# A change to a kernel

A Trainium2 kernel in raw Bass. Each change is traced through the code before it is run; then its result is given, and at the end why.

## The inputs

From the reference program:

~~~python
kernel_name = 'mk_early_fusion_d1_tok_img256_r4_17954a'
~~~

The reference program's inputs, by name, type and shape:

~~~text
x: float32 [16, 3, 224, 224]
txt: float32 [16, 512, 64]
L0_tok_W: float32 [64, 768]
L0_tok_b: float32 [64]
L0_attn_W_qkv: float32 [64, 192]
L0_attn_b_qkv: float32 [192]
L0_attn_W_out: float32 [64, 64]
L0_attn_b_out: float32 [64]
L0_ffn_hl_w: float32 [4, 16, 64]
L0_ffn_hl_b: float32 [4, 16]
L0_ffn_wq: float32 [4, 4, 16, 16]
L0_ffn_wk: float32 [4, 16, 16]
L0_ffn_wv: float32 [4, 16, 16]
L0_ffn_gate_w: float32 [4, 4, 64]
L0_ffn_gate_b: float32 [4, 4]
L0_ffn_ln_g: float32 [16]
L0_ffn_ln_b: float32 [16]
L0_ffn_fc1_w: float32 [16, 16]
L0_ffn_fc1_b: float32 [16]
L0_ffn_fc2_w: float32 [16, 16]
L0_ffn_fc2_b: float32 [16]
L0_ffn_fnorm_g: float32 [16]
L0_ffn_fnorm_b: float32 [16]
L0_ffn_fgate_w: float32 [4, 64]
~~~

## The kernel

This version passes the check below. Parts that the changes do not touch are left out, as marked.

~~~python
import numpy as np
from contextlib import ExitStack
import concourse.bass as bass
from concourse import mybir
from concourse.alu_op_type import AluOpType as ALU
ACT = mybir.ActivationFunctionType
AX = mybir.AxisListType
F32 = mybir.dt.float32
BF16 = mybir.dt.bfloat16
U8 = mybir.dt.uint8
P = 128
BATCH, CHANNELS, IMAGE, PATCH = 16, 3, 224, 16
GRID = IMAGE // PATCH
PATCHES = GRID * GRID
TEXT = 512
E = 64
SEQ = PATCHES + TEXT
TILES = -(-SEQ // P)
TAIL = SEQ - (TILES - 1) * P
PADDED = TILES * P
HEADS, EXPERTS, D = 4, 4, 16
PAIR = 2
PAIRS = BATCH // PAIR
KCHUNKS = CHANNELS * PATCH * PATCH // P
# ... lines 25 to 32 left out
RAWC = EXPERTS * (D + 1)
SELC = RAWC + EXPERTS * EXPERTS
def columns(parts):
    at, n = {}, 0
    for name, w in parts:
        at[name] = (n, n + w)
# ... lines 39 to 45 left out
def packed(columns_of, total, parts):
    w = np.zeros((P, total), np.float32)
    for name, row, block in parts:
        lo, hi = columns_of[name]
# ... lines 50 to 112 left out
UNITS = len(UNITS_S)
assert UNITS == len(UNITS_M) == 22
SLOTS = HEADS * UNITS
PIECES = ((12, 0, 0, BANK),
          (12, 0, BANK, SEQ),
          (18, 1, P, BANK),
          (18, 1, BANK, SEQ),
          (24, 2, 256, BANK),
          (24, 2, BANK, SEQ),
          (24, 3, 3 * P, BANK),
          (24, 3, BANK, SEQ),
          (27, 4, BANK, SEQ),
          (27, 5, 5 * P, SEQ))
LAST_UNIT = [max(u for u, x in enumerate(UNITS_S) if x[0] == j) for j in range(TILES)]
Q_PARTS, K_PARTS = (1, 1, 2, 2, 1, 3), (1, 2, 1, 2, 3, 1)
PARTS = len(Q_PARTS)
KDIM = PARTS * D
MROWS = 3
MASK_LAG, OT_AT, SEL_AT = 1, 27, 35
MAX_STEPS = (
# ... lines 133 to 144 stand in the diff
         for step in steps}
def query_tile(i):
    return (0, TAIL) if i == 0 else (TAIL + (i - 1) * P, P)
def rows(tile):
    return P if tile < TILES - 1 else TAIL
def build(nc, a, out):
    ctx = ExitStack()
    with ctx:
        signals = {}
        def S(name):
            if name not in signals:
                signals[name] = ctx.enter_context(nc.semaphore(name))
            return signals[name]
        def sb(name, shape, dt=F32, stack=ctx):
            return stack.enter_context(nc.sbuf_tensor(name, shape, dt))
# ... lines 160 to 173 left out
        GB = part3("gb").rearrange("p (n e) -> p n e", n=HEADS)
        LNG, LNB, FNG, FNB = (part3(name).rearrange("p (n d) -> p n d", n=HEADS) for name in ("lng", "lnb", "fng", "fnb"))
        NEG_HALF = sb("NEG_HALF", [P, HEADS * TILES])[:, :]
        PS = ctx.enter_context(nc.psum_tensor("PS", [P, 8, BANK], F32))
# ... lines 178 to 182 left out
        X = sb("X", [P, 2, PAIR, KCHUNKS, PATCHES], stack=first)
# ... lines 184 to 195 left out
        XNT = sb("XNT", [P, PADDED], stack=first)
        K2T = sb("K2T", [P, PADDED], stack=first)
        K2N = sb("K2N", [P, TILES, P + 1], stack=first)
        Q2T = sb("Q2T", [P, 2, PADDED], stack=first)
        Q4T = sb("Q4T", [P, PADDED], stack=first)
# ... lines 201 to 205 left out
        TMP = sb("TMP", [P, TILES, PAIR, E], stack=first)
        ST = sb("ST", [P, 9, TILES * PAIR], stack=first)
        (SUM, VAR, STD, RSTD, K2SE, RK, NQ, QLEN, FQ) = (ST[:, n, :] for n in range(9))
        EPS = sb("EPS", [P, 1], stack=first)
        SN = sb("SN", [P, 4], stack=first)
        first.close()
# ... lines 212 to 223 stand in the diff
        FMT = sb("FMT", [E, PADDED], BF16)
        HXT = sb("HXT", [P, PADDED])
        S4 = sb("S4", [P, 6, HEADS * TILES, EXPERTS])
        QA = [sb(f"QA{p}", [P, HEADS * EXPERTS, SEQ], BF16) for p in range(2)]
        KA = [sb(f"KA{p}", [P, HEADS, SEQ], BF16) for p in range(2)]
        MT = [sb(f"MT{p}", [P, HEADS, SEQ], U8) for p in range(2)]
        VA = [sb(f"VA{p}", [P, TILES, HEADS, 32]) for p in range(2)]
        XFT = [sb(f"XFT{p}", [P, PADDED]) for p in range(2)]
        Q1 = sb("Q1", [P, 2, SEQ], BF16)
        Q2 = sb("Q2", [P, 2, SEQ], BF16)
        Q3 = sb("Q3", [P, 2, SEQ], BF16)
        QR = sb("QR", [P, SEQ])
        K1 = sb("K1", [E, SEQ], BF16)
        K2B = sb("K2B", [E, SEQ], BF16)
        K3 = sb("K3", [E, SEQ], BF16)
        MK = sb("MK", [P, SEQ], U8)
        NM = sb("NM", [P, TILES, HEADS * EXPERTS])
        NP = sb("NP", [P, 2, HEADS * EXPERTS])
        NR = sb("NR", [P, TILES, 8])
        NB = sb("NB", [P, 2, TILES, 3, 8], BF16)
        NT = [sb(f"NT{h}", [24, SEQ], BF16) for h in range(2)]
        AC = sb("AC", [P, TILES, E])
        AS = sb("AS", [P, TILES, E])
        AN = sb("AN", [P, TILES, E])
        FOT = FXT[0:E, :]
        RD, LG, EG, W4 = (S4[:, n, :, :] for n in range(4))
        FL, FE = (S4[:, n, 0:TILES, :] for n in (4, 5))
        S1 = sb("S1", [P, 20, HEADS * TILES])
        def it_static(it):
            return it if isinstance(it, int) else None
        def schedule(eng, iteration, its=range(-1, BATCH + 1), slots=None):
            def run(it, p):
                t = it_static(it)
                known = t is not None
                iteration(it, p,
                          C=not known or 0 <= t < BATCH,
                          M=not known or 0 <= t + 1 < BATCH,
# ... lines 261 to 271 left out
        def apart(eng):
            eng.sem_inc(S("apart"), 1)
        def done(eng, step, times):
            group, steps = STEPS[step]
            eng.wait_ge(S(group), (times - 1) * len(steps) + steps.index(step) + 1)
        def at_least(eng, name, value):
            if isinstance(value, int) and value <= 0:
                return
            if name in STEPS:
                done(eng, name, value)
            else:
                eng.wait_ge(S(name), value)
        def halves(width):
            return ((0, width // 2), (width // 2, width))
        S_BANKS, M_BANKS, PV_BANK, MISC = (0, 1), (2, 3, 4), 5, 7
        def ring_bank(banks, p, slot):
            return banks[(slot + (p if SLOTS % len(banks) else 0)) % len(banks)]
        def bank_left(banks, it, p, slot):
            ring = len(banks)
            if slot >= ring:
                return it * SLOTS + slot - ring + 1
            last = max(x for x in range(SLOTS) if ring_bank(banks, 1 - p, x) == ring_bank(banks, p, slot))
            return (it - 1) * SLOTS + last + 1
        def first_out(it):
            return isinstance(it, int) and it == 1
        PROJ_HALF = (2, 0, 1)
        OUT_LAG, NORM_LAG = 0, 8
        PROJ_AT = (22, 27, 39, 42, 65, 73)
        V_AT, TURN_AT, RESID_AT = (3, 5), (18, 20), 21
# ... lines 301 to 307 stand in the diff
        TB = TILES * PAIR
        def pair(i):
            return H[:, i * PAIR:(i + 1) * PAIR, :, :].rearrange("p b t e -> p t b e")
        def pair_rows(i):
            return H[:, i * PAIR:(i + 1) * PAIR, :, :].rearrange("p b t e -> p (b t) e")
        def two_banks(bank, width=PADDED):
            return PS[:, bank:bank + 2, :].rearrange("p a n -> p (a n)")[:, 0:width]
        def per_token(x, width=E):
            return x.rearrange("p (t b o) -> p t b o", b=PAIR, o=1).broadcast_to((P, TILES, PAIR, width))
        def per_batch(x):
            return x.rearrange("p (b t o) -> p b t o", b=PAIR, o=1).broadcast_to((P, PAIR, TILES, E))
        def t2_part(lo, hi):
            return PS[:, 4:6, 0:TILES // 2 * (P + 2)].rearrange("p a (t n) -> p a t n", n=P + 2)[:, :, :, lo:hi]
# ... lines 321 to 324 left out
        def _(sp):
            sp.dma_start(W1S[:, :], a["w1"]).then_inc(S("w1_in"), 16)
            def patches(i):
                if i >= 2:
                    sp.wait_ge(S("tok_psum"), i - 1)
                sp.dma_start(X[:, i % 2, :, :, :], a["x"][i, :, :, :, :]).then_inc(S(f"x_in{i}"), 16)
# ... lines 331 to 341 left out
            def parts_in(b, p, half, first):
                h8, n2 = half * 8, half * 2
                sp.wait_ge(S("q3"), 6 * b + 2 * half + 4)
                if not first:
                    sp.wait_ge(S("scores"), (b - 2) * SLOTS + (half + 1) * SLOTS // 2)
# ... lines 347 to 355 left out
            def iteration(it, p, C, M, A, D1, prev_a, first):
# ... lines 357 to 360 left out
                if prev_a:
                    sp.wait_ge(S("cleared"), 7)
                    sp.wait_ge(S("pads"), 2 * (it + 1) + 2)
                    if not first:
                        sp.wait_ge(S("ot"), HEADS * it)
                    for e in range(EXPERTS):
                        sp.dma_start(MT[1 - p][32 * e:32 * e + D, :, :], MK[E:2 * E, :]).then_inc(S("pads_in"), 16)
# ... lines 368 to 371 left out
                if D1:
# ... lines 373 to 377 left out
                    sp.dma_start(o[:, SEQ - TAIL:SEQ, :].rearrange("o p e -> (o p) e"), OUT[0:TAIL, TILES - 1, :]
# ... lines 379 to 382 left out
        def _(pool):
            clears = [(XFT[0][E:P, :], 0.0), (XFT[0][E:E + 1, :], 1.0), (XFT[1][E:P, :], 0.0), (XFT[1][E:E + 1, :], 1.0), (NM[:, :, :], 0.0),
                      (MT[0][:, :, :], 1), (MT[1][:, :, :], 1), (QA[1][KDIM:P, :, :], 0.0), (OT[:, :], 1.0), (FXT[E:P, :], 0.0),
                      (FXT[E:E + 1, :], 1.0), (HXT[E:P, :], 0.0), (HXT[E:E + 1, :], 1.0)]
# ... lines 387 to 391 left out
            def iteration(it, p, C, M, A, D1, prev_a, first, slots=range(SLOTS)):
                def mask(b, n, j):
                    r = rows(j)
                    units = [u for u, x in enumerate(UNITS_S) if x[0] == j and x[1] == j * P]
                    pool.wait_ge(S("exped"), b * SLOTS + n * UNITS + max(units) + 1)
                    apart(pool)
# ... lines 398 to 404 stand in the diff
                            done(pool, "a_var", b + 1)
                            apart(pool)
                            pool.tensor_scalar(S1[:, 2, 0:TILES], S1[:, 1, 0:TILES], 1.0 / E, LN_EPS, ALU.mult, ALU.add
                                               ).then_inc(S("a_eps"), 1)
                            pool.wait_ge(S("a_eps"), b + 1)
                            pool.tensor_tensor(S1[:, 3, 0:TILES], S1[:, 2, 0:TILES], NEG_HALF[:, 0:TILES], ALU.pow
                                               ).then_inc(S("a_rstd"), 1)
# ... lines 412 to 417 stand in the diff
                                lo, hi = halves(SEQ)[c]
                                if half < 2:
                                    src, mid, low = QR[:, lo:hi], Q2[:, half, lo:hi], Q3[:, half, lo:hi]
                                else:
                                    src, mid, low = QR[0:E, lo:hi], K2B[:, lo:hi], K3[:, lo:hi]
                                pool.wait_ge(S("q_rest"), 6 * b + idx + 1)
                                apart(pool)
                                pool.tensor_scalar(mid, src, 1.0, 0.0, ALU.mult, ALU.add).then_inc(S("q2"), 1)
                                pool.wait_ge(S("q2"), 6 * b + idx + 1)
                                pool.tensor_tensor(low, src, mid, ALU.subtract).then_inc(S("q3"), 1)
                                if half == 2:
                                    pool.wait_ge(S("q3"), 6 * b + idx + 1)
                    if D1:
                        b = it - 1
# ... lines 432 to 438 stand in the diff
                            if slot == DEN_AT + 9 + n:
                                done(pool, "mix_w", b + 1)
                                k6 = slice(n * TILES, (n + 1) * TILES)
                                pool.tensor_tensor(MIXP[:, k6, :, :].rearrange("p k d e -> p k e d"),
# ... lines 443 to 448 stand in the diff
                                apart(pool)
                                pool.tensor_scalar(S1[:, v, :], S1[:, v - 1, :], 1.0 / D, INNER_EPS, ALU.mult, ALU.add
                                                   ).then_inc(S(f"{name}_eps"), 1)
                                pool.wait_ge(S(f"{name}_eps"), b + 1)
                                pool.tensor_tensor(S1[:, v + 1, :], S1[:, v, :], NEG_HALF, ALU.pow).then_inc(S(f"{name}_rstd"), 1)
                        if slot == SLOTS - 1:
                            done(pool, "fgate", b + 1)
                            if not first_out(it):
                                pool.wait_ge(S("out_dma"), 32 * b)
                            pool.tensor_tensor(OUT[:, :, :].rearrange("p t (n d) -> p (t n) d", n=HEADS),
                                               FO[:, :, :, :].rearrange("p t n d -> p (t n) d"),
                                               FE.rearrange("p t (n o) -> p (t n) o", o=1).broadcast_to((P, HEADS * TILES, D)),
                                               ALU.mult).then_inc(S("out_gated"), 1)
                            pool.wait_ge(S("out_gated"), b + 1)
                            pool.tensor_tensor(OUT[:, :, :], OUT[:, :, :], H[:, bass.ds(b, 1), :, :].rearrange("p o t e -> p (o t) e"),
                                               ALU.add).then_inc(S("out_made"), 1)
                    for n in range(-1, HEADS):
                        for j in range(TILES):
                            if slot == n * UNITS + LAST_UNIT[j] + MASK_LAG:
                                if n >= 0 and C:
# ... lines 469 to 478 left out
            for step in range(STEPS_FROM, PAIRS + 1):
                nx, back = step + 1, step - 1
                if 0 <= nx < PAIRS:
                    pool.wait_ge(S("rstd"), nx + 1)
                    at_least(pool, "gt_psum", nx - 1)
                    pool.tensor_tensor(XN[:, nx % 2, :, :].rearrange("p t (b e) -> p b t e", b=PAIR),
                                       XC[:, :, :].rearrange("p (b t) e -> p b t e", b=PAIR), per_batch(RSTD),
                                       ALU.mult).then_inc(S("xn"), 1)
                    pool.wait_ge(S("w_bvo"), 1)
                    pool.tensor_tensor(pair(nx), pair(nx),
                                       BVO[:, :].rearrange("p (t b e) -> p t b e", t=1, b=1).broadcast_to((P, TILES, PAIR, E)),
                                       ALU.add).then_inc(S("h_bias"), 1)
                early(pool, iteration, step, 0)
                if 0 <= back:
                    pool.wait_ge(S("t2"), 2 * (back + 1))
                    pool.wait_ge(S("h_vo"), back + 1)
                    pool.tensor_tensor(pair(back), pair(back), TMP[:, :, :, :], ALU.add).then_inc(S("h2_done"), 1)
# ... lines 496 to 499 left out
        def _(act):
            def iteration(it, p, C, M, A, D1, prev_a, first, slots=range(SLOTS)):
                def exponentials(slot):
                    n, u = divmod(slot, UNITS)
                    j, lo, w, e0, ne = UNITS_S[u]
                    count = it * SLOTS + slot
                    r = rows(j)
                    act.wait_ge(S("scores"), count + 1)
# ... lines 508 to 512 left out
                def raw(b, n):
# ... lines 514 to 516 left out
                    act.copy(RAW[:, n, :, :], PS[:, 7, 0:TILES * SELC].rearrange("p (t c) -> p t c", t=TILES)).then_inc(S("raw"), 1)
                def maxima(b, half):
                    act.wait_ge(S("max_psum"), 2 * b + half + 1)
                    at_least(act, f"max_in{half}", 16 * b)
                    act.copy(NT[half][:, :], PS[0:24, 7, 0:SEQ // 2].bitcast(BF16)).then_inc(S("max_sbuf"), 1)
                for slot in slots:
# ... lines 523 to 533 left out
                    if A:
                        b = it + 2
                        if slot == 4:
                            done(act, "a_centred", b + 1)
                            act.activation(AS[:, :, :], AC[:, :, :], ACT.Square).then_inc(S("a_squared"), 1)
                        for c, at in enumerate(TURN_AT):
                            if slot == at + OUT_LAG:
                                lo, hi = halves(PADDED)[c]
                                act.wait_ge(S("xft_psum"), 2 * b + c + 1)
                                act.copy(XFT[p][0:E, lo:hi], PS[0:E, 7, 0:hi - lo]).then_inc(S("xft"), 1)
                        if slot == RESID_AT + OUT_LAG and known_first_heads(b):
                            act.wait_ge(S("resid_psum"), b + 1)
                            act.copy(R[:, b, :, :], PS[:, MISC, 0:TILES * D].rearrange("p (t d) -> p t d", t=TILES)).then_inc(S("resid"), 1)
                        for idx, at in enumerate(PROJ_AT):
                            if slot == at + OUT_LAG:
                                half, c = PROJ_HALF[idx // 2], idx % 2
                                lo, hi = halves(SEQ)[c]
                                act.wait_ge(S("proj"), 6 * b + idx + 1)
                                at_least(act, "q3", 6 * b + idx - 1)
                                if half == 0:
                                    act.wait_ge(S("pads"), 2 * b + c + 1)
                                act.copy(QR[:, lo:hi], PS[:, MISC, 0:hi - lo]).then_inc(S("q_out"), 1)
                            if slot == at + OUT_LAG + 1:
                                half, c = PROJ_HALF[idx // 2], idx % 2
                                lo, hi = halves(SEQ)[c]
                                if c == 0 and half < 2:
                                    at_least(act, f"q_in{half}", 16 * PARTS * b)
                                if c == 0 and half == 2:
                                    at_least(act, "k_in0", 16 * PARTS * b)
                                    at_least(act, "k_in1", 16 * PARTS * b)
                                dst, src = (Q1[:, half, lo:hi], QR[:, lo:hi]) if half < 2 else (K1[:, lo:hi], QR[0:E, lo:hi])
                                act.wait_ge(S("q_out"), 6 * b + idx + 1)
                                act.copy(dst, src).then_inc(S("q1"), 1)
                    if M:
                        for c, at in enumerate(V_AT):
                            if slot == at + OUT_LAG:
# ... lines 570 to 574 left out
                                         ).then_inc(S("va"), 1)
                    if D1:
                        b = it - 1
                        if slot == DEN_AT + 5:
                            done(act, "gate_sub", b + 1)
                            act.activation(EG, LG, ACT.Exp).then_inc(S("gate_exp"), 1)
# ... lines 581 to 587 stand in the diff
                                lo, hi = halves(PADDED)[c]
                                act.wait_ge(S("fxt_psum"), 2 * b + c + 1)
                                act.copy(FXT[0:E, lo:hi], PS[0:E, 7, 0:hi - lo]).then_inc(S("fxt"), 1)
                        for c, at in enumerate(FO_AT):
                            if slot == at + OUT_LAG:
                                lo, hi = halves(PADDED)[c]
                                act.wait_ge(S("fot_psum"), 2 * b + c + 1)
                                act.copy(FOT[:, lo:hi], PS[0:E, 7, 0:hi - lo]).then_inc(S("fot"), 1)
                        if slot == FG_AT + 2:
                            done(act, "fg_sub", b + 1)
# ... lines 598 to 600 left out
            act.dma_start(W3S[:, :], a["w3"]).then_inc(S("w3_in"), 16)
            for step in range(STEPS_FROM, PAIRS + 1):
                tk, nx, mid, back = step + 2, step + 1, step, step - 1
# ... lines 604 to 612 left out
                if 0 <= nx < PAIRS:
                    act.wait_ge(S("centred"), nx + 1)
                    at_least(act, "var", nx)
                    act.activation(SQ[:, :, :], XC[:, :, :], ACT.Square).then_inc(S("squared"), 1)
# ... lines 617 to 624 left out
                if MID:
# ... lines 626 to 628 left out
                    act.activation(K2T[:, :], two_banks(2), ACT.Square, bias=BKQ[:, 0:1]).then_inc(S("k2t"), 1)
# ... lines 630 to 634 left out
                if BACK:
                    act.wait_ge(S("k_len2"), back + 1)
                    at_least(act, "k_scale", back)
                    act.activation(SN[:, 1:2], SN[:, 0:1], ACT.Sqrt, scale=float(SEQ)).then_inc(S("k_len"), 1)
# ... lines 639 to 645 left out
                if MID:
                    act.wait_ge(S("q_psum"), mid + 1)
                    at_least(act, "t2_psum", mid - 1)
                    act.activation(Q2T[:, mid % 2, :], two_banks(2), ACT.Square, bias=BKQ[:, 1:2]).then_inc(S("q2t"), 1)
                    act.wait_ge(S("q2t"), mid + 1)
                    at_least(act, "q4s_psum", mid)
                    act.activation(Q4T[:, :], Q2T[:, mid % 2, :], ACT.Square).then_inc(S("q4t"), 1)
                if tk < PAIRS:
# ... lines 654 to 657 left out
                    b = slice(tk * PAIR, (tk + 1) * PAIR)
# ... lines 659 to 661 left out
                early(act, iteration, step, 1)
# ... lines 663 to 665 left out
        def _(dve):
            def stage(ins, name):
                ins.then_inc(S(STEPS[name][0] if name in STEPS else name), 1)
            def iteration(it, p, C, M, A, D1, prev_a, first, slots=range(SLOTS)):
                def maximum(b, slot):
                    n, u = divmod(slot, UNITS)
                    i, lo, w, e0, ne = UNITS_M[u]
                    r = query_tile(i)[1]
                    heads = slice(n * EXPERTS + e0, n * EXPERTS + e0 + ne)
                    dst = NM[0:r, i, heads] if lo == 0 else NP[0:r, i - (TILES - 2), heads]
# ... lines 676 to 700 stand in the diff
                    at_least(dve, "raw_psum", b * HEADS + n)
                    stage(dve.tensor_tensor(OT[:, 0:SEQ], PS[:, PV_BANK:PV_BANK + 2, :].rearrange("p a w -> p (a w)")[:, 0:SEQ],
                                            MT[q][:, n, :], ALU.mult), "ot")
                def inner_norm(name, b, slot, at, src, v, gain, bias, dst):
                    k24 = HEADS * TILES
                    s1 = lambda x: S1[:, x, :].rearrange("p (k o) -> p k o", o=1).broadcast_to((P, k24, D))
# ... lines 707 to 721 stand in the diff
                    if slot == at + NORM_LAG + 1:
                        done(dve, f"{name}_norm", b + 1)
                        stage(dve.tensor_tensor(YC[:, :, :], YC[:, :, :], gain[:, 0:1, :].broadcast_to((P, k24, D)), ALU.mult), f"{name}_gain")
                    if slot == at + NORM_LAG + 2:
                        done(dve, f"{name}_gain", b + 1)
                        stage(dve.tensor_tensor(dst, YC[:, :, :] if name == "z" else YC[:, :, :].rearrange("p (n t) d -> p n t d", n=HEADS),
                                                bias[:, 0:1, :].broadcast_to((P, k24, D)) if name == "z" else
                                                bias[:, 0:1, :].rearrange("p o (t d) -> p o t d", t=1).broadcast_to((P, HEADS, TILES, D)),
                                                ALU.add), f"{name}_out")
                for slot in slots:
                    if M:
# ... lines 733 to 742 stand in the diff
                        if C and slot == OT_AT + n * UNITS:
                            sums(it, n, p)
                    if A:
                        b = it + 2
                        h = H[:, bass.ds(b, 1), :, :].rearrange("p o t e -> p (o t) e")
                        s1 = lambda x: S1[:, x, 0:TILES].rearrange("p (t o) -> p t o", o=1).broadcast_to((P, TILES, E))
                        if slot == 1:
# ... lines 750 to 761 stand in the diff
                        if slot == 9:
                            dve.wait_ge(S("a_rstd"), b + 1)
                            stage(dve.tensor_tensor(AN[:, :, :], AC[:, :, :], s1(3), ALU.mult), "a_norm")
                        for idx, at in enumerate(PROJ_AT):
                            if slot == at + OUT_LAG + 2:
                                half, c = PROJ_HALF[idx // 2], idx % 2
                                lo, hi = halves(SEQ)[c]
                                r = P if half < 2 else E
# ... lines 770 to 780 stand in the diff
                        bc4 = lambda x: S1[:, x, :].rearrange("p (k o) -> p k o", o=1).broadcast_to((P, k24, EXPERTS))
                        if slot == DEN_AT:
                            dve.wait_ge(S("raw"), HEADS * (b + 1))
# ... lines 784 to 797 stand in the diff
                            stage(dve.tensor_tensor(LG, LG, bc4(17), ALU.subtract), "gate_sub")
                        if slot == DEN_AT + 6:
                            dve.wait_ge(S("gate_exp"), b + 1)
                            stage(dve.reduce_sum(S1[:, 18, :], EG, AX.X), "gate_sum")
                        if slot == DEN_AT + 6:
                            stage(dve.tensor_tensor(W4, EG, RD, ALU.mult), "gate_den")
                        if slot == DEN_AT + 7:
                            done(dve, "gate_sum", b + 1)
                            stage(dve.reciprocal(S1[:, 19, :], S1[:, 18, :]), "gate_rec")
                        if slot == DEN_AT + 8:
                            done(dve, "gate_rec", b + 1)
                            done(dve, "gate_den", b + 1)
                            stage(dve.tensor_tensor(W4, W4, bc4(19), ALU.mult), "mix_w")
                        if slot == MIX_AT:
                            dve.wait_ge(S("mixed"), HEADS * (b + 1))
                            stage(dve.reduce_sum(Y[:, :, :], MIXP[:, :, :, :], AX.X), "mixture")
                        if slot == MIX_AT + 1:
                            done(dve, "mixture", b + 1)
# ... lines 816 to 829 stand in the diff
                                dve.wait_ge(S("fc1_psum"), 2 * b + c + 1)
                                dve.wait_ge(S("fxt_mask"), 2 * b + c + 1)
                                stage(dve.scalar_tensor_tensor(HXT[0:E, lo:hi], PS[0:E, MISC, 0:hi - lo], 0.0, FMT[:, lo:hi],
# ... lines 833 to 841 stand in the diff
                        inner_norm("z", b, slot, Z_AT, Y[:, :, :], 12, FNG, FNB, FO[:, :, :, :].rearrange("p t n d -> p (t n) d"))
                        bf = lambda x: S1[:, x, 0:TILES].rearrange("p (t o) -> p t o", o=1).broadcast_to((P, TILES, HEADS))
                        if slot == FG_AT + 1:
                            dve.wait_ge(S("fg_psum"), b + 1)
                            stage(dve.tensor_copy(FL, PS[:, MISC, 0:TILES * HEADS].rearrange("p (t n) -> p t n", n=HEADS)), "fg_logits")
                        if slot == FG_AT + 1:
                            done(dve, "fg_logits", b + 1)
                            stage(dve.reduce_max(S1[:, 14, 0:TILES], FL, AX.X), "fg_max")
                        if slot == FG_AT + 1:
                            done(dve, "fg_max", b + 1)
                            stage(dve.tensor_tensor(FL, FL, bf(14), ALU.subtract), "fg_sub")
                        if slot == SLOTS - 1:
                            dve.wait_ge(S("fg_exp"), b + 1)
                            stage(dve.reduce_sum(S1[:, 14, 0:TILES], FE, AX.X), "fg_sum")
                        if slot == SLOTS - 1:
                            done(dve, "fg_sum", b + 1)
                            stage(dve.reciprocal(S1[:, 15, 0:TILES], S1[:, 14, 0:TILES]), "fg_rec")
                        if slot == SLOTS - 1:
                            done(dve, "fg_rec", b + 1)
# ... lines 861 to 863 left out
            def attention_weights():
# ... lines 865 to 867 left out
                dve.reduce_sum(CM[:, :], wkq, AX.X).then_inc(S("w_mean"), 1)
                dve.wait_ge(S("w_mean"), 1)
                dve.tensor_scalar(CM[:, :], CM[:, :], 1.0 / E, None, ALU.mult).then_inc(S("w_mean"), 1)
# ... lines 871 to 884 left out
                dve.tensor_tensor(BVO[:, :], BVW[:, :], part2("bout"), ALU.add).then_inc(S("w_bvo"), 1)
            def main_weights():
# ... lines 887 to 889 left out
                dve.wait_ge(S("w3_in"), 16)
# ... lines 891 to 894 left out
                for half in range(2):
                    dve.tensor_scalar(WQ[0:E + 1, half, :].rearrange("p (o h) -> p h o", o=D),
                                      PS[0:E + 1, 0, half * P:(half + 1) * P].rearrange("p (h o) -> p h o", o=D),
                                      float(D) ** 0.5, None, ALU.mult).then_inc(S("w_main"), 1)
# ... lines 899 to 901 left out
                dve.tensor_copy(WV[0:E + 1, :, 0:D], PS[0:E + 1, 0, 320:384].rearrange("p (n d) -> p n d", n=HEADS)).then_inc(S("w_main"), 1)
                dve.memset(WV[E:E + 1, :, D:D + 1], 1.0).then_inc(S("w_main"), 1)
# ... lines 904 to 980 left out
        def _(pe):
            last_taken = [None, 0]
            def iteration(it, p, C, M, A, D1, prev_a, first, slots=range(SLOTS)):
# ... lines 984 to 1018 left out
                def weighted_sums(b, n, q, piece):
                    _, j, lo, hi = PIECES[piece]
# ... lines 1021 to 1046 left out
                def turn_maxima(b, half):
# ... lines 1048 to 1054 left out
                    mm.then_inc(S("max_psum"), 1)
# ... lines 1056 to 1059 left out
                for slot in slots:
# ... lines 1061 to 1085 left out
                    if A:
# ... lines 1087 to 1100 left out
                        for idx, at in enumerate(PROJ_AT):
                            if slot == at:
                                half, c = PROJ_HALF[idx // 2], idx % 2
                                lo, hi = halves(SEQ)[c]
# ... lines 1105 to 1109 left out
                                pe.matmul(side(hi - lo), w, XFT[p][:, lo:hi], start=True, stop=True).then_inc(S("proj"), 1)
# ... lines 1111 to 1120 left out
                    if D1:
                        b = it - 1
                        for c, at in enumerate(FX_AT):
                            if slot == at:
# ... lines 1125 to 1127 left out
                                turn(lambda t: FX[:, t, :, :], *((0, TILES // 2), (TILES // 2, TILES))[c]).then_inc(S("fxt_psum"), 1)
                        for c, at in enumerate(FC1_AT):
                            if slot == at:
                                lo, hi = halves(PADDED)[c]
                                side_bank("hxt", 2 * b + c + 1)
                                pe.wait_ge(S("fxt"), 2 * b + c + 1)
                                pe.matmul(side(hi - lo), F1, FXT[:, lo:hi], start=True, stop=True).then_inc(S("fc1_psum"), 1)
                        if slot == FC2_AT:
                            side_bank("fc2", b + 1)
                            pe.wait_ge(S("hxt"), 2 * b + 2)
# ... lines 1138 to 1273 left out
~~~

## The check

Each version is built for the chip and then run in the instruction-level simulator with its race detector on. The run must end, and the outputs must be finite and agree with the reference within bounds. A version can fail by a data race, a semaphore race, a deadlock, NaN or inf, wrong values, a read of memory that it has not written, or a refusal by the build. The simulator fills memory that was never written with NaN and refuses most reads of bytes that still belong to an earlier tile.

## Change 1, to the kernel above

~~~diff
--- before.py
+++ after.py
@@ -133,12 +133,12 @@
     "max_whole", "max1", "max_rest", "max2", "max3"
 )
 NORM_STEPS = (
-    "a_sum", "a_mean", "a_centred", "a_var", "a_norm"
+    "a_sum", "a_centred", "a_var", "a_norm"
 )
 FF_STEPS = (
-    "den_rec", "gate_logits", "gate_biased", "gate_max", "gate_sub", "gate_sum", "gate_den", "gate_rec",
-    "mix_w", "mixture", "y_in", "y_sum", "y_mean", "y_centred", "y_var", "y_norm", "y_gain", "y_out",
-    "fx_mask", "fc2", "z_in", "z_sum", "z_mean", "z_centred", "z_var", "z_norm", "z_gain", "z_out",
+    "den_rec", "gate_logits", "gate_max", "gate_sub", "gate_sum", "gate_den", "gate_rec",
+    "mix_w", "mixture", "y_in", "y_sum", "y_centred", "y_var", "y_norm", "y_gain", "y_out",
+    "fc2", "z_in", "z_sum", "z_centred", "z_var", "z_norm", "z_gain", "z_out",
     "fg_logits", "fg_max", "fg_sub", "fg_sum", "fg_rec", "fgate"
 )
 STEPS = {step: (group, steps) for group, steps in (("max_steps", MAX_STEPS), ("norm_steps", NORM_STEPS), ("ff_steps", FF_STEPS))
@@ -212,12 +212,11 @@
         PT = [sb(f"PT{j}", [P, EXPERTS, SEQ - j * P]) for j in range(TILES)]
         OT = sb("OT", [P, PADDED])
         RAW = sb("RAW", [P, HEADS, TILES, SELC])
-        GL = sb("GL", [P, HEADS * TILES, EXPERTS, EXPERTS])
+        GL = sb("GL", [P, HEADS * TILES, EXPERTS, EXPERTS + 1])
         MIXP = sb("MIXP", [P, HEADS * TILES, D, EXPERTS])
         Y = sb("Y", [P, HEADS * TILES, D])
         YC = sb("YC", [P, HEADS * TILES, D])
         FX = sb("FX", [P, TILES, HEADS, D])
-        FM = sb("FM", [P, TILES, HEADS, D], BF16)
         FO = sb("FO", [P, TILES, HEADS, D])
         OUT = sb("OUT", [P, TILES, E])
         FXT = sb("FXT", [P, PADDED])
@@ -301,7 +300,8 @@
         DEN_AT, MIX_AT, Y_AT = 16, 31, 33
         FX_AT, FC1_AT, FC2_AT, Z_AT = (49, 50), (51, 54), 60, 63
         FO_AT, FG_AT = (76, 78), 82
-        MAX0_AT, MAX1_AT = 56, 11
+        MAX0_AT, MAX1_AT = 62, 16
+        SPLIT0_AT, SPLIT1_AT = (48, 49, 50, 51, 52), (4, 5, 6, 7, 8)
         CLEARS, WIDE_CLEARS = 13, 3
         def known_first_heads(b):
             return isinstance(b, int) and b < HEADS
@@ -398,7 +398,36 @@
                     pool.affine_select(out=PT[j][0:r, :, 0:r], in_=PT[j][0:r, :, 0:r], pattern=[[0, EXPERTS], [1, r]],
                                        compare_op=ALU.is_ge, fill=0.0, base=0, channel_multiplier=-1
                                        ).then_inc(S("masked"), 1)
+                def split_maxima(b, half, step):
+                    h8 = slice(half * 8, half * 8 + 8)
+                    count = 2 * b + half + 1
+                    if step == 0:
+                        pool.wait_ge(S("maxed"), b * SLOTS + (half + 1) * SLOTS // 2)
+                        pool.tensor_tensor(NM[:, TILES - 2:TILES, h8], NM[:, TILES - 2:TILES, h8], NP[:, :, h8], ALU.min).then_inc(S("max_steps"), 1)
+                    if step == 1:
+                        done(pool, "max_whole", count)
+                        at_least(pool, "max_psum", count - 2)
+                        pool.tensor_copy(NB[:, half, :, 0, :], NM[:, :, h8]).then_inc(S("max_steps"), 1)
+                    if step == 2:
+                        done(pool, "max1", count)
+                        pool.tensor_tensor(NR[:, :, :], NM[:, :, h8], NB[:, half, :, 0, :], ALU.subtract).then_inc(S("max_steps"), 1)
+                    if step == 3:
+                        done(pool, "max_rest", count)
+                        pool.tensor_copy(NB[:, half, :, 1, :], NR[:, :, :]).then_inc(S("max_steps"), 1)
+                    if step == 4:
+                        done(pool, "max2", count)
+                        pool.tensor_tensor(NB[:, half, :, 2, :], NR[:, :, :], NB[:, half, :, 1, :], ALU.subtract).then_inc(S("max_steps"), 1)
                 for slot in slots:
+                    for step in range(5):
+                        if M and slot == SPLIT0_AT[step]:
+                            split_maxima(it + 1, 0, step)
+                        if C and slot == SPLIT1_AT[step]:
+                            split_maxima(it, 1, step)
+                    if slot == 10 and it_static(it) == -1:
+                        pool.wait_ge(S("w3_in"), 16)
+                        for n in range(HEADS):
+                            pool.tensor_copy(GL[:, n * TILES:(n + 1) * TILES, :, EXPERTS:EXPERTS + 1].rearrange("p t g o -> p t (g o)"),
+                                             GB[:, n:n + 1, :].broadcast_to((P, TILES, EXPERTS))).then_inc(S("gate_bias"), 1)
                     if A:
                         b = it + 2
                         if slot == 8:
@@ -412,6 +441,12 @@
                         if slot == 9 and it_static(it) == -1:
                             pool.wait_ge(S("a_rstd"), 2)
                             clear(CLEARS - 5, CLEARS)
+                        for c, at in enumerate(PROJ_AT[:2]):
+                            if slot == at + OUT_LAG + 2:
+                                lo, hi = halves(SEQ)[c]
+                                pool.wait_ge(S("q_out"), 6 * b + c + 1)
+                                at_least(pool, "pads_in", 16 * EXPERTS * b)
+                                pool.tensor_scalar(MK[E:2 * E, lo:hi], QR[E:2 * E, lo:hi], 0.0, 0.0, ALU.is_equal, ALU.is_equal).then_inc(S("pads"), 1)
                         for idx, at in enumerate(PROJ_AT):
                             if slot == at + OUT_LAG + 3:
                                 half, c = PROJ_HALF[idx // 2], idx % 2
@@ -432,7 +467,7 @@
                         if slot == DEN_AT + 1:
                             pool.wait_ge(S("raw"), HEADS * (b + 1))
                             done(pool, "den_rec", b + 1)
-                            pool.tensor_tensor(GL[:, :, :, :].rearrange("p k g e -> p k e g"), RAW[:, :, :, RAWC:SELC].rearrange("p n t (e g) -> p (n t) e g", e=EXPERTS),
+                            pool.tensor_tensor(GL[:, :, :, 0:EXPERTS].rearrange("p k g e -> p k e g"), RAW[:, :, :, RAWC:SELC].rearrange("p n t (e g) -> p (n t) e g", e=EXPERTS),
                                                RD.rearrange("p k (e o) -> p k e o", o=1).broadcast_to((P, HEADS * TILES, EXPERTS, EXPERTS)),
                                                ALU.mult).then_inc(S("gate_parts"), 1)
                         for n in range(HEADS):
@@ -443,6 +478,12 @@
                                                    RAW[:, n, :, 0:RAWC].rearrange("p t (e c) -> p t e c", e=EXPERTS)[:, :, :, 0:D],
                                                    W4[:, k6, :].rearrange("p k (e o) -> p k e o", o=1).broadcast_to((P, TILES, EXPERTS, D)),
                                                    ALU.mult).then_inc(S("mixed"), 1)
+                        for c, at in enumerate(FX_AT):
+                            if slot == at + 1:
+                                lo, hi = halves(PADDED)[c]
+                                pool.wait_ge(S("fxt"), 2 * b + c + 1)
+                                at_least(pool, "hxt", 2 * (b - 1) + c + 1)
+                                pool.tensor_scalar(FMT[:, lo:hi], FXT[0:E, lo:hi], 0.0, 0.0, ALU.is_equal, ALU.is_equal).then_inc(S("fxt_mask"), 1)
                         for name, at, v in (("y", Y_AT + 4, 6), ("z", Z_AT + 4, 12)):
                             if slot == at:
                                 done(pool, f"{name}_var", b + 1)
@@ -581,7 +622,7 @@
                         for name, at in (("y", Y_AT + 2), ("z", Z_AT + 2)):
                             if slot == at:
                                 done(act, f"{name}_centred", b + 1)
-                                act.activation(GL[:, :, :, :].rearrange("p k e g -> p k (e g)"), YC[:, :, :], ACT.Square
+                                act.activation(AS[:, :, :].rearrange("p t (n d) -> p (t n) d", n=HEADS), YC[:, :, :], ACT.Square
                                                ).then_inc(S(f"{name}_squared"), 1)
                         for c, at in enumerate(FX_AT):
                             if slot == at + OUT_LAG:
@@ -676,25 +717,6 @@
                     dve.wait_ge(S("max_scores"), b * SLOTS + slot + 1)
                     dve.tensor_reduce(dst, PS[0:r, ring_bank(M_BANKS, 1 - p, slot), 0:ne * w].rearrange("p (e w) -> p e w", e=ne), AX.X, ALU.max,
                                       negate=True).then_inc(S("maxed"), 1)
-                def split_maxima(b, half, step):
-                    h8 = slice(half * 8, half * 8 + 8)
-                    count = 2 * b + half + 1
-                    if step == 0:
-                        dve.wait_ge(S("maxed"), b * SLOTS + (half + 1) * SLOTS // 2)
-                        stage(dve.tensor_tensor(NM[:, TILES - 2:TILES, h8], NM[:, TILES - 2:TILES, h8], NP[:, :, h8], ALU.min), "max_whole")
-                    if step == 1:
-                        done(dve, "max_whole", count)
-                        at_least(dve, "max_psum", count - 2)
-                        stage(dve.tensor_copy(NB[:, half, :, 0, :], NM[:, :, h8]), "max1")
-                    if step == 2:
-                        done(dve, "max1", count)
-                        stage(dve.tensor_tensor(NR[:, :, :], NM[:, :, h8], NB[:, half, :, 0, :], ALU.subtract), "max_rest")
-                    if step == 3:
-                        done(dve, "max_rest", count)
-                        stage(dve.tensor_copy(NB[:, half, :, 1, :], NR[:, :, :]), "max2")
-                    if step == 4:
-                        done(dve, "max2", count)
-                        stage(dve.tensor_tensor(NB[:, half, :, 2, :], NR[:, :, :], NB[:, half, :, 1, :], ALU.subtract), "max3")
                 def sums(b, n, q):
                     dve.wait_ge(S("summed"), (b * HEADS + n + 1) * TILES)
                     dve.wait_ge(S("pads_in"), 16 * EXPERTS * (b + 1))
@@ -707,15 +729,12 @@
                     if slot == at:
                         done(dve, f"{name}_in", b + 1)
                         stage(dve.reduce_sum(S1[:, v - 3, :], src, AX.X), f"{name}_sum")
-                    if slot == at:
+                    if slot == at + 1:
                         done(dve, f"{name}_sum", b + 1)
-                        stage(dve.tensor_scalar(S1[:, v - 2, :], S1[:, v - 3, :], 1.0 / D, None, ALU.mult), f"{name}_mean")
-                    if slot == at + 1:
-                        done(dve, f"{name}_mean", b + 1)
-                        stage(dve.tensor_tensor(YC[:, :, :], src, s1(v - 2), ALU.subtract), f"{name}_centred")
+                        stage(dve.scalar_tensor_tensor(YC[:, :, :], s1(v - 3), -1.0 / D, src, ALU.mult, ALU.add), f"{name}_centred")
                     if slot == at + 3:
                         dve.wait_ge(S(f"{name}_squared"), b + 1)
-                        stage(dve.reduce_sum(S1[:, v - 1, :], GL[:, :, :, :].rearrange("p k e g -> p k (e g)"), AX.X), f"{name}_var")
+                        stage(dve.reduce_sum(S1[:, v - 1, :], AS[:, :, :].rearrange("p t (n d) -> p (t n) d", n=HEADS), AX.X), f"{name}_var")
                     if slot == at + NORM_LAG:
                         dve.wait_ge(S(f"{name}_rstd"), b + 1)
                         stage(dve.tensor_tensor(YC[:, :, :], YC[:, :, :], s1(v + 1), ALU.mult), f"{name}_norm")
@@ -733,10 +752,6 @@
                         if slot == 0:
                             dve.wait_ge(S("cleared"), 5)
                         maximum(it + 1, slot)
-                        if SLOTS // 2 <= slot < SLOTS // 2 + 5:
-                            split_maxima(it + 1, 0, slot - SLOTS // 2)
-                    if C and slot < 5:
-                        split_maxima(it, 1, slot)
                     if D1 and slot == OT_AT + 3 * UNITS - SLOTS:
                         sums(it - 1, HEADS - 1, 1 - p)
                     for n in range(HEADS - 1):
@@ -750,12 +765,9 @@
                             if it_static(it) == -2:
                                 dve.wait_ge(S("h2_done"), 1)
                             stage(dve.reduce_sum(S1[:, 0, 0:TILES], h, AX.X), "a_sum")
-                        if slot == 2:
+                        if slot == 3:
                             done(dve, "a_sum", b + 1)
-                            stage(dve.tensor_scalar(S1[:, 16, 0:TILES], S1[:, 0, 0:TILES], 1.0 / E, None, ALU.mult), "a_mean")
-                        if slot == 3:
-                            done(dve, "a_mean", b + 1)
-                            stage(dve.tensor_tensor(AC[:, :, :], h, s1(16), ALU.subtract), "a_centred")
+                            stage(dve.scalar_tensor_tensor(AC[:, :, :], s1(0), -1.0 / E, h, ALU.mult, ALU.add), "a_centred")
                         if slot == 6:
                             dve.wait_ge(S("a_squared"), b + 1)
                             stage(dve.reduce_sum(S1[:, 1, 0:TILES], AS[:, :, :], AX.X), "a_var")
@@ -770,11 +782,6 @@
                                 top = Q1[:, half, lo:hi] if half < 2 else K1[:, lo:hi]
                                 dve.wait_ge(S("q1"), 6 * b + idx + 1)
                                 stage(dve.tensor_tensor(QR[0:r, lo:hi], QR[0:r, lo:hi], top, ALU.subtract), "q_rest")
-                        for c, at in enumerate(PROJ_AT[:2]):
-                            if slot == at + OUT_LAG + 3:
-                                lo, hi = halves(SEQ)[c]
-                                at_least(dve, "pads_in", 16 * EXPERTS * b)
-                                stage(dve.tensor_scalar(MK[E:2 * E, lo:hi], QR[E:2 * E, lo:hi], 0.0, None, ALU.not_equal), "pads")
                     if D1:
                         b = it - 1
                         k24 = HEADS * TILES
@@ -784,14 +791,10 @@
                             stage(dve.reciprocal(RD, RAW[:, :, :, 0:RAWC].rearrange("p n t (e c) -> p (n t) e c", e=EXPERTS)[:, :, :, D]), "den_rec")
                         if slot == DEN_AT + 3:
                             dve.wait_ge(S("gate_parts"), b + 1)
+                            dve.wait_ge(S("gate_bias"), HEADS)
                             stage(dve.reduce_sum(LG, GL[:, :, :, :], AX.X), "gate_logits")
-                        if slot == DEN_AT + 3:
+                        if slot == DEN_AT + 4:
                             done(dve, "gate_logits", b + 1)
-                            stage(dve.tensor_tensor(LG.rearrange("p (n t) g -> p n t g", n=HEADS), LG.rearrange("p (n t) g -> p n t g", n=HEADS),
-                                                    GB[:, :, :].rearrange("p n (t g) -> p n t g", t=1).broadcast_to((P, HEADS, TILES, EXPERTS)),
-                                                    ALU.add), "gate_biased")
-                        if slot == DEN_AT + 4:
-                            done(dve, "gate_biased", b + 1)
                             stage(dve.reduce_max(S1[:, 17, :], LG, AX.X), "gate_max")
                         if slot == DEN_AT + 4:
                             done(dve, "gate_max", b + 1)
@@ -816,14 +819,6 @@
                             dve.wait_ge(S("resid"), HEADS)
                             stage(dve.tensor_tensor(Y[:, :, :], Y[:, :, :], R[:, :, :, :].rearrange("p n t d -> p (n t) d"), ALU.add), "y_in")
                         inner_norm("y", b, slot, Y_AT, Y[:, :, :], 6, LNG, LNB, FX[:, :, :, :].rearrange("p t n d -> p n t d"))
-                        if slot == Y_AT + NORM_LAG + 3:
-                            done(dve, "y_out", b + 1)
-                            stage(dve.tensor_scalar(FM[:, :, :, :], FX[:, :, :, :], 0.0, None, ALU.not_equal), "fx_mask")
-                        for c, at in enumerate(FX_AT):
-                            if slot == at + OUT_LAG:
-                                lo, hi = halves(PADDED)[c]
-                                dve.wait_ge(S("fxt"), 2 * b + c + 1)
-                                stage(dve.tensor_scalar(FMT[:, lo:hi], FXT[0:E, lo:hi], 0.0, None, ALU.not_equal), "fxt_mask")
                         for c, at in enumerate(FC1_AT):
                             if slot == at + 1:
                                 lo, hi = halves(PADDED)[c]
@@ -833,9 +828,8 @@
                                                                ALU.max, ALU.mult), "hxt")
                         if slot == FC2_AT + 1:
                             dve.wait_ge(S("fc2_psum"), b + 1)
-                            done(dve, "fx_mask", b + 1)
-                            flat = lambda x: x[:, :, :, :].rearrange("p t n d -> p (t n d)")
-                            stage(dve.tensor_tensor(Y[:, :, :].rearrange("p k d -> p (k d)"), PS[:, MISC, 0:TILES * E], flat(FM), ALU.mult), "fc2")
+                            stage(dve.scalar_tensor_tensor(Y[:, :, :].rearrange("p k d -> p (k d)"), FX[:, :, :, :].rearrange("p t n d -> p (t n d)"), 0.0,
+                                                           PS[:, MISC, 0:TILES * E], ALU.not_equal, ALU.mult), "fc2")
                         if slot == FC2_AT + 2:
                             done(dve, "fc2", b + 1)
                             stage(dve.tensor_tensor(Y[:, :, :], Y[:, :, :], FX[:, :, :, :].rearrange("p t n d -> p (t n) d"), ALU.add), "z_in")
~~~

### Trace

1. Hunks in order.
 - `NORM_STEPS`/`FF_STEPS`: lose the two means, `z_mean`, `gate_biased` and `fx_mask`; thresholds of `norm_steps` and `ff_steps` shift.
 - Buffers: `GL` gets a fifth inner column; `FM` goes.
 - Constants: `MAX0_AT` 62, `MAX1_AT` 16; new `SPLIT0_AT` 48–52 and `SPLIT1_AT` 4–8.
 - Pool: gains `split_maxima` (`NM`, `NP`, `NB`, `NR`, `max_steps`), the `gate_bias` copies, the `MK` mask (`pads`), the `FMT` mask (`fxt_mask`), and the sliced `GL` write.
 - ACT: the y/z squares go to `AS`.
 - DVE: loses the moved work; fuses mean into centring, and mask into `fc2`.

2. Step order against the tables. DVE issues `den_rec`, `gate_logits` (19), `gate_max`, `gate_sub` (20), `gate_sum`, `gate_den` (22), `gate_rec` (23), `mix_w` (24), `mixture` (31), `y_in`, `y_sum` (33), `y_centred` (34), `y_var` (36), `y_norm` to `y_out` (41–43), `fc2` (61), `z_in` (62), `z_sum` (63), then z likewise, then the gate. That is the new `FF_STEPS` order. `NORM_STEPS`: slots 1, 3, 6, 9 give its four names. Counts agree.

3. `max_steps` on Pool. In iteration it=-1 `M` holds and `C` does not: slots 48–52 run count 1, values 1–5. At it=0, slots 4–8 run count 2 (6–10) and slots 48–52 count 3 (11–15). A middle trip alternates 2it+2, 2it+3. At it=15, `M` is false and half 1 gives count 32, ending at 160. All increments now come from Pool, so no second producer exists. Each of steps 1–4 waits on the step before it, and `max_whole` at count c needs (c-1)*5+1, which covers the previous `max3`. The single `NR` is therefore not overwritten while step 4 of the earlier half still reads it.

4. Does DVE overwrite `NM`/`NP` under Pool? They were formerly ordered on one engine. Half 0 of batch b is read in slots 48–50; DVE's next write there is slot 0 of the following iteration, behind `dve.wait_ge(S("max_scores"), ...)`. PE turns that half at slot 62, before issuing those later scores. If `turn_maxima` waits for `max3`, the chain is Pool, PE, `max_scores`, DVE. Half 1 is read at 4–6, turned at 16, rewritten from slot 44. The body of `turn_maxima` is left out, but it consumes `NB`, whose last writer was and is `max3`; its PE lines are untouched. In the other direction Pool waits on `maxed`, e.g. 44 for batch 0, half 0, reached by DVE in slot 43.

5. Could moving the turns deadlock or collide on bank 7? Pool at 48–52 depends on DVE slot 43; PE at 62 depends on Pool 52. Slot 16 depends on Pool 8, which needs DVE's slot 87 of the previous iteration. Nothing printed asks slot 62 of an earlier slot. Slot 62 lies between `FC2_AT` 60 and `PROJ_AT` 65, and 16 before `TURN_AT` 18; `side_bank` is left out, though its printed calls name the evacuation to wait for.

6. `gate_bias`. At it=-1, slot 10, four copies after `w3_in`. `GL[:, n * TILES:(n + 1) * TILES, :, EXPERTS:EXPERTS + 1]` becomes [P,6,4], as does the broadcast `GB`. DVE waits `gate_bias` for 4 before `reduce_sum(LG, GL...)`, and `gate_parts` writes only columns 0–3, so the bias survives every trip. `(g o)` merges a stride-5 dimension with a size-1 one; whether the builder accepts that is not printed. Is the copy too early, since `GL` reuses token-phase space? The default `its=range(-1, BATCH + 1)` shows it=-1 belongs to the main schedule, and slot 9 ahead waits `a_rstd` for 2, which stands behind DVE's slot 6. The `OT` and `FXT` clears in the same reused region sit at that point.

7. Do the squares still use `GL`? They would overwrite the bias; both ACT and `y_var`/`z_var` now name `AS`. 6*64 = 24*16 = 384 elements. `AS` users: `a_squared` at slot 4, `a_var` 6, y 35/36, z 65/66. y's write waits `y_centred`, issued by DVE after its `a_rstd` wait, which follows `a_var`. z's write follows `y_norm`, which waits `y_rstd`, from `y_var`. Next iteration's slot 4 waits `a_centred`, after `z_norm` has waited `z_rstd`. No overlap remains.

8. `MK` on Pool, slots 24 and 29. `PROJ_HALF[0]` is 2, so `q_rest` writes `QR[0:E]` while the mask reads `QR[E:2 * E]`, ready by `q_out` 6b+c+1. (x==0)==0 equals x!=0. ACT's half-0 overwrite waits `pads` 2b+c+1. `MK` reuse waits `pads_in` 64b. Those transfers, in iteration it, need `pads` 2(it+1)+2, finished in the previous iteration, and `ot` 4it, from DVE slot 5; neither needs Pool past slot 24. No cycle.

9. `FMT` on Pool, slots 50/51, after `fxt`. For b=0 the `hxt` thresholds are -1 and 0, skipped; for b=1 they are 1 and 2, so the previous readers have finished. `hxt` waits `fxt_mask`. `FOT` overwrites `FXT` at 76 after `fot_psum`, whose chain follows `z_out`, after `hxt`, after `fxt_mask`. These tensor_scalars lack the `apart(pool)` found before others of their kind; the purpose of `apart` is not shown, and the Trainium skill does not say.

10. The fused arithmetic. Existing use fixes the form as (in0 op0 scalar) op1 in1: sum*(-1/D)+src, sum*(-1/E)+h, and (FX!=0)*PSUM are correct. Only one operand of `fc2` is PSUM, within the Trainium skill's PSUM page limit of one PSUM tensor input for VectorE. Pool touches no PSUM, as that page requires. The removed `fx_mask` wait is replaced through `y_out`, `fxt_psum`, `fxt`, `fxt_mask`, `hxt`, already awaited by DVE.

11. S1 row 3 holds `a_rstd` and then `y_sum`. `a_norm` reads it at slot 9; `y_sum` writes it at 33; `y_centred` reads it at 34. The next `a_rstd` comes after `a_var`, and `y_norm` has by then passed through `y_rstd`. Space: `GL` grows 384 bytes, `FM` frees 768; the total shrinks.

12. No fault follows from printed lines. The riskiest new access is Pool's read of `NM` against DVE's next maxima, closed by the `max_scores` wait behind PE's turn. The residual doubts are a build refusal at the `(g o)` view or the unseparated Pool instructions. The forecast is that the version should pass.

Verdict before the run: it passes the check (chance of passing: 74 in 100).

### Result

The version was refused by the build.

~~~text
AssertionError: tensor_tensor on nc.gpsimd: min with in0 dt.float32, in1 dt.float32 and out dt.float32 has no Pool-engine datapath: with a floating-point out the Pool engine runs only pow, or add, subtract and mult on floating-point inputs (neuron-cc: NCC_IBIR766 "the Pool engine only supports pow/add/subtract/mult for float TensorTensor", or NCC_IXCG966 / NCC_IXCG083 when in0 is a 32- or 64-bit integer); use nc.vector.tensor_tensor
  line 265, in schedule: run(it, it % 2)
  line 257, in run: iteration(it, p,
  line 423, in iteration: split_maxima(it + 1, 0, step)
  line 406, in split_maxima: pool.tensor_tensor(NM[:, TILES - 2:TILES, h8], NM[:, TILES - 2:TILES, h8], NP[:, :, h8], ALU.min).then_inc(S("max_steps"), 1)
~~~

## Trying a fix

The message says that Pool's `tensor_tensor` has no datapath for `min` on float32 inputs with a float32 out; with a float out only `pow`, `add`, `subtract` and `mult` run there. The traceback goes through `split_maxima(it + 1, 0, step)` to step 0, which takes `ALU.min` of `NM` and `NP`. Change 1 moved that step from DVE with the four that follow. Those are copies and subtractions, which the rule allows, and no other printed Pool `tensor_tensor` uses `min`. A repair can take this minimum on DVE and signal Pool. Leaving `max_whole` in `max_steps` would give that semaphore two producers. A semaphore of its own avoids this and leaves `max_steps` to Pool.

~~~diff
--- before.py
+++ after.py
@@ -131,5 +131,5 @@
 MASK_LAG, OT_AT, SEL_AT = 1, 27, 35
 MAX_STEPS = (
-    "max_whole", "max1", "max_rest", "max2", "max3"
+    "max1", "max_rest", "max2", "max3"
 )
 NORM_STEPS = (
@@ -402,9 +402,6 @@
                     h8 = slice(half * 8, half * 8 + 8)
                     count = 2 * b + half + 1
-                    if step == 0:
-                        pool.wait_ge(S("maxed"), b * SLOTS + (half + 1) * SLOTS // 2)
-                        pool.tensor_tensor(NM[:, TILES - 2:TILES, h8], NM[:, TILES - 2:TILES, h8], NP[:, :, h8], ALU.min).then_inc(S("max_steps"), 1)
                     if step == 1:
-                        done(pool, "max_whole", count)
+                        pool.wait_ge(S("max_whole"), count)
                         at_least(pool, "max_psum", count - 2)
                         pool.tensor_copy(NB[:, half, :, 0, :], NM[:, :, h8]).then_inc(S("max_steps"), 1)
@@ -718,4 +715,8 @@
                     dve.tensor_reduce(dst, PS[0:r, ring_bank(M_BANKS, 1 - p, slot), 0:ne * w].rearrange("p (e w) -> p e w", e=ne), AX.X, ALU.max,
                                       negate=True).then_inc(S("maxed"), 1)
+                def whole_maxima(b, half):
+                    h8 = slice(half * 8, half * 8 + 8)
+                    dve.wait_ge(S("maxed"), b * SLOTS + (half + 1) * SLOTS // 2)
+                    stage(dve.tensor_tensor(NM[:, TILES - 2:TILES, h8], NM[:, TILES - 2:TILES, h8], NP[:, :, h8], ALU.min), "max_whole")
                 def sums(b, n, q):
                     dve.wait_ge(S("summed"), (b * HEADS + n + 1) * TILES)
@@ -753,4 +754,8 @@
                             dve.wait_ge(S("cleared"), 5)
                         maximum(it + 1, slot)
+                        if slot == SLOTS // 2:
+                            whole_maxima(it + 1, 0)
+                    if C and slot == 0:
+                        whole_maxima(it, 1)
                     if D1 and slot == OT_AT + 3 * UNITS - SLOTS:
                         sums(it - 1, HEADS - 1, 1 - p)
~~~

DVE takes the minimum in slots 44 and 0, as before the change, ahead of Pool's copies in slots 49 and 5. `max_whole` reaches 2b + half + 1 for each half, which is what Pool awaits, and `max_steps` now counts four per half. The patch needs one more semaphore and no space. The left-out PE wait likely names `max3` and so follows the shorter table. Later instructions, such as the bf16 `FMT` comparison, the build had not reached; they are the main risk, but a pass is more likely. Chance of passing: 68 in 100.

The patched version failed with a data race.

~~~text
RaceCondition: Serialization hazard (Pool instruction with Q7 core 4 reading SBUF partitions 64-79 then Pool instruction with Q7 core 0 reading SBUF partitions 64-79): the earlier instruction is Pool instruction #50 and engine Pool is only synchronized with Pool instructions through #49 when the current instruction issues; two Q7 cores both reading, or both writing, the same 16 SBUF partitions at the same time can corrupt data and hang the Pool engine (seen on trn2 hardware). Make the Pool engine wait for the earlier instruction's completion before it issues the current one.
Earlier instruction:
I-854 :  PL TensorTensor wait:S[h_vo]>=6 out=[dt.float32@H_set+3840:[[6144, 128], [64, 6], [384, 2], [1, 64]]] in=[dt.float32@H_set+3840:[[6144, 128], [64, 6], [384, 2], [1, 64]], dt.float32@TMP_set:[[768, 128], [1, 768]]] op=AluOpType.add  update:S[h2_done]++1
Current instruction:
[cut]
~~~

### A second try, on top of the first

The first fault is gone: the build passed, and a hazard it hid now shows. The earlier instruction, waiting `h_vo` for 6 (`back` 5), is the `h2_done` addition: 128 partitions, core 4 reading 64-79. The current one is cut. It is likely the `MK` mask, whose operand starts at partition `E` = 64, so core 0 reads 64-79. Its waits, `q_out` and `pads_in`, cover no earlier Pool instruction. A repair needs matching cores and a completed Pool predecessor. Masking all rows gives the first, but then needs `q_rest`, since DVE rewrites `QR[0:E]`. Two slots later Pool has waited on its own `q3`, which also orders the mask after the one-row clears at partition `E`. The `gate_bias` copies followed those clears with no printed wait, so they move ahead of them.

~~~diff
--- before.py
+++ after.py
@@ -421,9 +421,4 @@
                         if C and slot == SPLIT1_AT[step]:
                             split_maxima(it, 1, step)
-                    if slot == 10 and it_static(it) == -1:
-                        pool.wait_ge(S("w3_in"), 16)
-                        for n in range(HEADS):
-                            pool.tensor_copy(GL[:, n * TILES:(n + 1) * TILES, :, EXPERTS:EXPERTS + 1].rearrange("p t g o -> p t (g o)"),
-                                             GB[:, n:n + 1, :].broadcast_to((P, TILES, EXPERTS))).then_inc(S("gate_bias"), 1)
                     if A:
                         b = it + 2
@@ -438,11 +433,15 @@
                         if slot == 9 and it_static(it) == -1:
                             pool.wait_ge(S("a_rstd"), 2)
+                            pool.wait_ge(S("w3_in"), 16)
+                            for n in range(HEADS):
+                                pool.tensor_copy(GL[:, n * TILES:(n + 1) * TILES, :, EXPERTS:EXPERTS + 1].rearrange("p t g o -> p t (g o)"),
+                                                 GB[:, n:n + 1, :].broadcast_to((P, TILES, EXPERTS))).then_inc(S("gate_bias"), 1)
                             clear(CLEARS - 5, CLEARS)
                         for c, at in enumerate(PROJ_AT[:2]):
-                            if slot == at + OUT_LAG + 2:
+                            if slot == at + OUT_LAG + 4:
                                 lo, hi = halves(SEQ)[c]
-                                pool.wait_ge(S("q_out"), 6 * b + c + 1)
+                                pool.wait_ge(S("q_rest"), 6 * b + c + 1)
                                 at_least(pool, "pads_in", 16 * EXPERTS * b)
-                                pool.tensor_scalar(MK[E:2 * E, lo:hi], QR[E:2 * E, lo:hi], 0.0, 0.0, ALU.is_equal, ALU.is_equal).then_inc(S("pads"), 1)
+                                pool.tensor_scalar(MK[:, lo:hi], QR[:, lo:hi], 0.0, 0.0, ALU.is_equal, ALU.is_equal).then_inc(S("pads"), 1)
                         for idx, at in enumerate(PROJ_AT):
                             if slot == at + OUT_LAG + 3:
~~~

The mask now runs in slots 26 and 31, each core on its own partitions and behind Pool's wait on `q3`. ACT's overwrites of `QR` in slots 39 and 42 still wait for `pads`, and the `pads` counts do not change. The lower rows of `MK` have no printed reader, and `QR` is written in full. The copies rest on the left-out `clear` separating `OT` from `FXT`, which it likely does. Another unsynchronised pair elsewhere could still show, so passing is somewhat more likely than not. Chance of passing: 66 in 100.

The patched version passed the check.

The run confirms that `min` on DVE with its own `max_whole` semaphore, and both masks without `apart(pool)`, pass the check; the version was not run on a chip. The patch cures both faults, giving up `max_whole` on Pool and two slots of `MK` earliness. Naming the mask was a guess. "cover no earlier Pool instruction" is false: the message has Pool synchronised through #49, only not with #50, and for later batches `pads_in` follows `pads`, from Pool. "A repair needs matching cores and a completed Pool predecessor" asks too much: by the rule in the message, either one keeps that pair apart. Moving the `gate_bias` copies rests on the left-out `clear`; no run tested it alone.

## Why change 1 failed

By the build's message, a float32 `tensor_tensor` minimum has no Pool form. Before the change it stood on `dve`, and every printed Pool `tensor_tensor` used an operation that the rule allows.

The second fault has its own rule: two Q7 cores must not both read, or both write, the same 16 SBUF partitions at once, and cores are counted from the operand's start partition. The Trainium skill's GPSIMD page says that consecutive Pool instructions are no barrier between cores. `MK` was formerly written by DVE.

On a chip. The build refuses this version, so no program exists and nothing reaches a chip.

The trace in hindsight. Step 3 is where the trace first passed over the first fault. Its counts are right for the version it traced; steps 4 and 5 followed the order against DVE and PE, but none tested `ALU.min` as a Pool operation. Step 10's only operand test for Pool was "Pool touches no PSUM". Step 12's forecast of a pass was therefore false, and the one build refusal it feared was at the `(g o)` view.

Step 8 passed over the second fault, which the last run bears out as likely the `MK` mask. It followed the mask's waits and `QR` rows, and found no cycle, but did not ask which core serves partition 64 or which Pool instruction went before. The operand's start at `E` was the printed sign.

Of the doubts left in step 12, the `(g o)` view remains in the patched version, so it builds. The `FMT` mask of step 9 also stands there unchanged, without `apart(pool)`, and passes. The counts in steps 2 and 11 hold for the version as traced.

To carry over. When a `tensor_tensor` moves from VectorE to Pool, check its ALU operation and dtypes before its order: by the message, a floating-point output there allows only pow, or add, subtract and mult on floating-point inputs, so a float32 `min` of that form must stay off Pool. Then compare the operands' start partitions in any two Pool instructions with no wait or explicit drain that covers the earlier one, adjacent or not: where two operands that are both read, or both written, start at different partitions and overlap, two cores can meet on the same partitions.
